# A change to a kernel

A Trainium2 kernel in raw Bass. Each change is traced through the code before it is run; then its result is given, and at the end why.

## The reference

~~~python
import numpy as np
import jax
import jax.numpy as jnp
def _softmax(x, axis=-1):
    return jax.nn.softmax(x, axis=axis)
def _gelu(x):
    return jax.nn.gelu(x, approximate=True)
def _silu(x):
    return jax.nn.silu(x)
def _sigmoid(x):
    return jax.nn.sigmoid(x)
def _layernorm(x, axis=-1, eps=1e-05):
    m = jnp.mean(x, axis=axis, keepdims=True)
    v = jnp.var(x, axis=axis, keepdims=True)
    return (x - m) / jnp.sqrt(v + eps)
def _scatter_add(tgt, idx, src, axis=0):
    return tgt.at[idx].add(src)
def _segment_sum(src, seg, n):
    return jax.ops.segment_sum(src, seg, n)
kernel_name = 'mk_adj_resnorm_d1_adj_r2_c579a3'
def setup_inputs(seed: int=0):
    np.random.seed(seed)
    _w = jnp.asarray
    def _rec_inputs():
        import jax
        import jax.numpy as jnp
        _gk = jax.random.key(seed)
        x = -0.0002928 + 1 * jax.random.normal(jax.random.fold_in(_gk, 1), (4096, 256), jnp.float32)
        _a = jax.random.bernoulli(jax.random.fold_in(_gk, 2), 0.00195312, (4096, 4096))
        _a = jnp.logical_or(_a, jnp.swapaxes(_a, -1, -2))
        _a = jnp.logical_or(_a, jnp.eye(4096, dtype=bool))
        _af = _a.astype(jnp.float32)
        _af = _af * jax.random.uniform(jax.random.fold_in(_gk, 3), (4096, 4096), jnp.float32, 0.05, 5.41998)
        adj = _af
        return (x, adj)
    x, adj = _rec_inputs()
    def _L0_gnn_setup():
        import jax, jax.numpy as jnp
        import numpy as np
        N = 4096
        D = 256
        EPS = 1e-12
        key = jax.random.key(seed)
        k1, k2 = jax.random.split(key)
        cur = jax.random.normal(k1, (N, D), dtype=jnp.float32)
        incidence_m = jax.random.normal(k2, (N, N), dtype=jnp.float32)
        return {'cur': cur, 'incidence_m': incidence_m}
    _L0_gnn_all = _L0_gnn_setup()
    _L0_gnn_in = {k: v for k, v in _L0_gnn_all.items() if k in ()}
    del _L0_gnn_all
    return {'x': x, 'adj': adj}
def reference(x, adj):
    import jax
    import jax.numpy as jnp
    def _L0_gnn_ref(cur, incidence_m):
        import jax, jax.numpy as jnp
        import numpy as np
        N = 4096
        D = 256
        EPS = 1e-12
        mask = incidence_m > 0
        head = jax.lax.stop_gradient(mask.astype(incidence_m.dtype))
        head = head / jnp.maximum(jnp.sqrt(jnp.sum(head * head, axis=-1, keepdims=True)), EPS)
        inc = incidence_m + head
        edge_fea = inc @ cur
        edge_degree = jnp.sum(inc, axis=-1, keepdims=True)
        return edge_fea / edge_degree
    x = _layernorm(x + _L0_gnn_ref(x, adj), axis=-1)
    return x
_drawn_inputs = setup_inputs
def setup_inputs(seed=0):
    import zlib
    import numpy as np
    out = dict(_drawn_inputs(seed))
    spreads = {}
    factors = {}
    for name, (base, spread) in spreads.items():
        noise = np.random.default_rng([zlib.crc32(name.encode()), seed]).standard_normal(out[name].shape)
        drawn = base * np.exp(spread * noise) if base else spread * noise
        out[name] = jnp.asarray(drawn.astype(out[name].dtype))
    for name, factor in factors.items():
        out[name] = (out[name] * factor).astype(out[name].dtype)
    return out
~~~

## The kernel

This version passes the check below.

~~~python
import concourse.bass as bass
from concourse import mybir
from contextlib import ExitStack
def gnn_resnorm_kernel(nc: bass.Bass, x: bass.AP, adj: bass.AP, out: bass.AP):
    fp32 = mybir.dt.float32
    fp32r = mybir.dt.float32r
    bf16 = mybir.dt.bfloat16
    ALU = mybir.AluOpType
    ACT = mybir.ActivationFunctionType
    P = 128
    N, D = x.shape
    TILES = N // P
    SQ = 32
    G = P // SQ
    COLS = N // G
    B = COLS // SQ
    NATIVE = 8
    SPLIT = B - NATIVE
    EPS = 1e-5
    SIGN_SCALE = 2.0 ** 60
    SIGN_BIAS = -2.0 ** -90
    SLOT = 16 * G
    adj_v = adj.rearrange("(t q r) (g c) -> t g r q c", q=G, r=SQ, g=G)
    x_v = x.rearrange("(g b j) d -> g j b d", g=G, j=SQ)
    x_rows = x.rearrange("(t p) d -> t p d", p=P)
    out_rows = out.rearrange("(t p) d -> t p d", p=P)
    ctx = ExitStack()
    with ctx:
        def sb(name, shape, dt):
            return ctx.enter_context(nc.sbuf_tensor(name, shape, dt))
        def pb(name, shape, dt):
            return ctx.enter_context(nc.psum_tensor(name, shape, dt))
        def sem(name):
            return ctx.enter_context(nc.semaphore(name))
        raw = sb("raw", [P, 2, G, COLS], fp32)
        inc = sb("inc", [P, G, COLS], fp32)
        incT = sb("incT", [P, 2, B, G, SQ], fp32)
        inc_hi = sb("inc_hi", [P, 2, SPLIT, G, SQ], fp32r)
        inc_lo = sb("inc_lo", [P, 2, SPLIT, G, SQ], fp32r)
        x_split = sb("x_split", [P, SPLIT, 2, D], fp32r)
        x_native = sb("x_native", [P, NATIVE, D], fp32)
        xres = sb("xres", [P, 2, D], fp32)
        sign_out = sb("sign_out", [P, COLS], bf16)
        sign_sum = sb("sign_sum", [P, 2, G], fp32)
        count = sb("count", [P, 2, G], fp32)
        norm = sb("norm", [P, 2, G], fp32)
        deg_part = sb("deg_part", [P, 2, G], fp32)
        half = sb("half", [P, G], fp32)
        quarter = sb("quarter", [P, 1], fp32)
        minus_half = sb("minus_half", [P, 1], fp32)
        sign_bias = sb("sign_bias", [P, 1], fp32)
        quad_sum = sb("quad_sum", [P, P], fp32)
        own_quarter = sb("own_quarter", [P, G], fp32)
        deg_pick = sb("deg_pick", [P, G], fp32)
        deg = sb("deg", [P, 1], fp32)
        rdeg = sb("rdeg", [P, 1], fp32)
        y_main = sb("y_main", [P, D], fp32)
        y = sb("y", [P, 2, D], fp32)
        stats = sb("stats", [P, 6], fp32)
        stats_seen = sb("stats_seen", [P, 1], fp32)
        mean_var = sb("mean_var", [P, 2, 2], fp32)
        var_eps = sb("var_eps", [P, 2], fp32)
        rstd = sb("rstd", [P, 2], fp32)
        result = sb("result", [P, 2, D], fp32)
        scaled = [pb(f"scaled{i}", [P, COLS], fp32) for i in range(2)]
        edge = [pb(f"edge{i}", [P, 512], fp32) for i in range(2)]
        count_ps = pb("count_ps", [P, 512], fp32)
        deg_ps = pb("deg_ps", [P, 512], fp32)
        raw_in = [[sem(f"raw_in{s}{q}") for q in range(G)] for s in range(2)]
        x_in = [sem(f"x_in{i}") for i in range(3)]
        x_native_in = sem("x_native_in")
        x_hi_ready = sem("x_hi_ready")
        x_hi_act_ready = sem("x_hi_act_ready")
        x_lo_ready = sem("x_lo_ready")
        xres_in = [sem(f"xres_in{s}") for s in range(2)]
        consts_ready = sem("consts_ready")
        const_step = sem("const_step")
        signs_ready = sem("signs_ready")
        count_summed = sem("count_summed")
        count_ready = sem("count_ready")
        norm_ready = sem("norm_ready")
        scaled_ready = sem("scaled_ready")
        inc_ready = sem("inc_ready")
        incT_ready = sem("incT_ready")
        hi_ready = sem("hi_ready")
        hi_pool_ready = sem("hi_pool_ready")
        lo_ready = sem("lo_ready")
        edge_ready = sem("edge_ready")
        deg_summed = sem("deg_summed")
        dve_step = sem("dve_step")
        y_ready = sem("y_ready")
        var_ready = sem("var_ready")
        rstd_ready = sem("rstd_ready")
        result_ready = sem("result_ready")
        stored = [sem(f"stored{s}") for s in range(2)]
        block = ctx.enter_context(nc.Block())
        PAIRS = TILES // 2
        XB = 8
        X_CHUNKS = SPLIT // XB
        ACT_HI = [0, 3]
        POOL_HI = [1, 2]
        STEPS = 5
        def x_stage(c):
            if c < 2:
                half_buf = incT[:, 1, :, :, :].rearrange("p b q j -> p (b q j)")[:, c * XB * D:(c + 1) * XB * D]
            else:
                half_buf = raw[:, 1, 0:2, :].rearrange("p q c -> p (q c)")
            return half_buf.rearrange("p (b d) -> p b d", d=D)
        def x_part(c, h):
            return x_split[:, XB * c:XB * (c + 1), h, :]
        def hi_of(s, q):
            return inc_hi[:, s, :, q, :]
        @block.sync
        def _(sp):
            def load_quarter(t, s, q, reuse):
                if reuse:
                    sp.wait_ge(inc_ready, G * t - 2 * G + q + 1)
                for g in range(G):
                    sp.dma_start(raw[SQ * g:SQ * (g + 1), s, q, :], adj_v[t, g, :, q, :]).then_inc(raw_in[s][q], 16)
            def load_residual(t, s, reuse):
                if reuse:
                    sp.wait_ge(y_ready, t - 1)
                sp.dma_start(xres[:, s, :], x_rows[t]).then_inc(xres_in[s], 16)
            def store(t, s):
                sp.wait_ge(result_ready, t + 1)
                sp.dma_start(out_rows[t], result[:, s, :]).then_inc(stored[s], 16)
            for q in range(G):
                load_quarter(0, 0, q, False)
            for g in range(G):
                sp.dma_start(x_native[SQ * g:SQ * (g + 1), :, :], x_v[g, :, SPLIT:B, :]).then_inc(x_native_in, 16)
            for c in range(X_CHUNKS):
                for g in range(G):
                    sp.dma_start(x_stage(c)[SQ * g:SQ * (g + 1)], x_v[g, :, XB * c:XB * (c + 1), :]).then_inc(x_in[c], 16)
            for q in (2, 3, 0, 1):
                if q == 0:
                    sp.wait_ge(x_lo_ready, X_CHUNKS)
                load_quarter(1, 1, q, False)
            for s in range(2):
                for q in range(G):
                    load_quarter(2 + s, s, q, True)
                load_residual(s, s, False)
            with sp.Fori(2, PAIRS) as u:
                for s in range(2):
                    t = 2 * u + s
                    for q in range(G):
                        load_quarter(t, s, q, True)
                    store(t - 4, s)
                    load_residual(t - 2, s, True)
            for s in range(2):
                store(TILES - 4 + s, s)
                load_residual(TILES - 2 + s, s, True)
            for s in range(2):
                store(TILES - 2 + s, s)
            for s in range(2):
                sp.wait_ge(stored[s], 16 * PAIRS)
        @block.scalar
        def _(act):
            def sign_quarter(t, s, u, q, first=False, reuse=True):
                act.wait_ge(raw_in[s][q], (u + 1) * SLOT)
                if not first:
                    act.wait_ge(signs_ready, G * t + q)
                if q == 0 and reuse:
                    act.wait_ge(count_summed, t - 1)
                nc.scalar.activation(sign_out[:, :], raw[:, s, q, :], ACT.Sign, scale=SIGN_SCALE,
                                     bias=sign_bias[:, 0:1], accum_out=sign_sum[:, s, q:q + 1]).then_inc(signs_ready, 1)
            def scale_quarter(t, s, q, reuse):
                if q == 0:
                    act.wait_ge(norm_ready, t + 1)
                if reuse or q >= 2:
                    act.wait_ge(inc_ready, G * t + q - 1)
                nc.scalar.mul(scaled[q % 2][:, :], raw[:, s, q, :], norm[:, s, q:q + 1]).then_inc(scaled_ready, 1)
            def round_quarter(t, s, q, reuse):
                if reuse:
                    act.wait_ge(edge_ready, t - 1)
                act.wait_ge(incT_ready, G * t + q + 1)
                nc.scalar.copy(hi_of(s, q), incT[:, s, 0:SPLIT, q, :]).then_inc(hi_ready, 1)
            act.wait_ge(consts_ready, 1)
            def tile(t, s, u, reuse_scaled=True, reuse_hi=True, signs1=True, signs2=True):
                if signs1:
                    sign_quarter(t + 1, 1 - s, u + s, 2)
                scale_quarter(t, s, 2, reuse_scaled)
                if signs1:
                    sign_quarter(t + 1, 1 - s, u + s, 3)
                round_quarter(t, s, 0, reuse_hi)
                scale_quarter(t, s, 3, reuse_scaled)
                if signs2:
                    sign_quarter(t + 2, s, u + 1, 0)
                    sign_quarter(t + 2, s, u + 1, 1)
                if signs1:
                    scale_quarter(t + 1, 1 - s, 0, True)
                    scale_quarter(t + 1, 1 - s, 1, True)
                round_quarter(t, s, 3, reuse_hi)
            for q in range(G):
                sign_quarter(0, 0, 0, q, first=(q == 0), reuse=False)
            scale_quarter(0, 0, 0, False)
            scale_quarter(0, 0, 1, False)
            for c in range(2, X_CHUNKS):
                act.wait_ge(x_in[c], SLOT)
                nc.scalar.copy(x_part(c, 0), x_stage(c)).then_inc(x_hi_act_ready, 1)
            sign_quarter(1, 1, 0, 0, reuse=False)
            sign_quarter(1, 1, 0, 1, reuse=False)
            tile(0, 0, 0, reuse_scaled=False, reuse_hi=False)
            tile(1, 1, 0, reuse_hi=False)
            with act.Fori(1, PAIRS - 1) as u:
                tile(2 * u, 0, u)
                tile(2 * u + 1, 1, u)
            tile(TILES - 2, 0, PAIRS - 1, signs2=False)
            tile(TILES - 1, 1, PAIRS - 1, signs1=False, signs2=False)
        @block.gpsimd
        def _(pool):
            nc.gpsimd.memset(quad_sum[:, :], 0.0).then_inc(const_step, 1)
            nc.gpsimd.memset(half[:, :], 0.5)
            nc.gpsimd.memset(minus_half[:, :], -0.5)
            nc.gpsimd.memset(sign_bias[:, :], SIGN_BIAS)
            nc.gpsimd.memset(own_quarter[:, :], 0.0).then_inc(const_step, 1)
            pool.wait_ge(const_step, 2)
            for g in range(G):
                v = quad_sum[:, :].rearrange("p (g j) -> p g j", g=G)
                nc.gpsimd.affine_select(out=v, in_=v, compare_op=ALU.not_equal, fill=0.5, base=-SQ * g,
                                        pattern=[[0, G], [-1, SQ]], channel_multiplier=1).then_inc(const_step, 1)
                pool.wait_ge(const_step, 3 + g)
            for g in range(G):
                last = nc.gpsimd.memset(own_quarter[SQ * g:SQ * (g + 1), g:g + 1], 2.0)
            last.then_inc(consts_ready, 1)
            def norm_of(t, s):
                pool.wait_ge(count_ready, t + 1)
                nc.gpsimd.tensor_tensor(norm[:, s, :], count[:, s, :], half[:, :], ALU.pow).then_inc(norm_ready, 1)
            def rstd_of(t, s):
                pool.wait_ge(var_ready, t + 1)
                nc.gpsimd.tensor_tensor(rstd[:, s:s + 1], var_eps[:, s:s + 1], minus_half[:, :],
                                        ALU.pow).then_inc(rstd_ready, 1)
            def round_quarter(t, s, q, reuse):
                if reuse:
                    pool.wait_ge(edge_ready, t - 1)
                pool.wait_ge(incT_ready, G * t + q + 1)
                nc.gpsimd.tensor_tensor(quarter[:, :], half[:, 0:1], half[:, 0:1], ALU.mult)
                nc.gpsimd.tensor_scalar(hi_of(s, q), incT[:, s, 0:SPLIT, q, :], 1.0, 1.0,
                                        ALU.mult, ALU.mult).then_inc(hi_pool_ready, 1)
            def low_quarter(t, s, q):
                if q in ACT_HI:
                    pool.wait_ge(hi_ready, len(ACT_HI) * t + ACT_HI.index(q) + 1)
                else:
                    pool.wait_ge(hi_pool_ready, len(POOL_HI) * t + POOL_HI.index(q) + 1)
                nc.gpsimd.tensor_tensor(inc_lo[:, s, :, q, :], incT[:, s, 0:SPLIT, q, :], hi_of(s, q).bitcast(fp32),
                                        ALU.subtract).then_inc(lo_ready, 1)
            norm_of(0, 0)
            def tile(t, s, reuse=True, more=True):
                low_quarter(t, s, 0)
                if more:
                    norm_of(t + 1, 1 - s)
                round_quarter(t, s, 1, reuse)
                low_quarter(t, s, 1)
                if reuse:
                    rstd_of(t - 2, s)
                round_quarter(t, s, 2, reuse)
                low_quarter(t, s, 2)
                low_quarter(t, s, 3)
            tile(0, 0, reuse=False)
            tile(1, 1, reuse=False)
            with pool.Fori(1, PAIRS - 1) as u:
                tile(2 * u, 0)
                tile(2 * u + 1, 1)
            tile(TILES - 2, 0)
            tile(TILES - 1, 1, more=False)
            for s in range(2):
                rstd_of(TILES - 2 + s, s)
        @block.vector
        def _(dve):
            def split_x(c):
                if c < 2:
                    dve.wait_ge(x_in[c], SLOT)
                    nc.vector.tensor_copy(x_part(c, 0), x_stage(c)).then_inc(x_hi_ready, 1)
                    dve.wait_ge(x_hi_ready, c + 1)
                else:
                    dve.wait_ge(x_hi_act_ready, c - 1)
                nc.vector.tensor_tensor(x_part(c, 1), x_stage(c), x_part(c, 0).bitcast(fp32),
                                        ALU.subtract).then_inc(x_lo_ready, 1)
            def count_of(t, s):
                dve.wait_ge(count_summed, t + 1)
                nc.vector.tensor_scalar(count[:, s, :], count_ps[:, 0:G], float(N // 2), 1.0,
                                        ALU.add, ALU.max).then_inc(count_ready, 1)
            def inc_quarter(t, s, q, reuse, reuse_deg):
                if reuse:
                    dve.wait_ge(incT_ready, G * t - G + q + 1)
                if reuse_deg and q == 0:
                    dve.wait_ge(deg_summed, t - 1)
                dve.wait_ge(scaled_ready, G * t + q + 1)
                nc.vector.scalar_tensor_tensor(inc[:, q, :], raw[:, s, q, :], 0.0, scaled[q % 2][:, :],
                                               ALU.is_gt, ALU.add,
                                               accum_out=deg_part[:, s, q:q + 1]).then_inc(inc_ready, 1)
            def transpose_quarter(t, s, q, reuse):
                if reuse:
                    dve.wait_ge(edge_ready, t - 1)
                dve.wait_ge(inc_ready, G * t + q + 1)
                nc.vector.transpose(incT[:, s, :, q, :],
                                    inc[:, q, :].rearrange("p (b j) -> p b j", j=SQ)).then_inc(incT_ready, 1)
            def residual(t, s, u):
                def step(ins, k):
                    ins.then_inc(dve_step, 1)
                def after(k):
                    dve.wait_ge(dve_step, STEPS * t + k)
                dve.wait_ge(deg_summed, t + 1)
                step(nc.vector.scalar_tensor_tensor(deg_pick[:, :], deg_ps[:, 0:G], 1.0, own_quarter[:, :],
                                                    ALU.mult, ALU.mult, accum_out=deg[:, :]), 1)
                yield
                after(1)
                step(nc.vector.reciprocal(rdeg[:, :], deg[:, :]), 2)
                yield
                dve.wait_ge(edge_ready, t + 1)
                dve.wait_ge(xres_in[s], 16 * (u + 1))
                after(2)
                step(nc.vector.scalar_tensor_tensor(y_main[:, :], edge[s][:, D:2 * D], rdeg[:, :], xres[:, s, :],
                                                    ALU.mult, ALU.add), 3)
                yield
                after(3)
                nc.vector.scalar_tensor_tensor(y[:, s, :], edge[s][:, 0:D], rdeg[:, :], y_main[:, :],
                                               ALU.mult, ALU.add).then_inc(y_ready, 1)
                yield
                dve.wait_ge(y_ready, t + 1)
                step(nc.vector.bn_stats(stats[:, :], y[:, s, :]), 4)
                yield
                after(4)
                nc.vector.tensor_copy(stats_seen[:, :], stats[:, 0:1])
                step(nc.vector.bn_aggr(mean_var[:, s, :], stats[:, :]), 5)
                yield
                after(5)
                nc.vector.tensor_scalar(var_eps[:, s:s + 1], mean_var[:, s, 1:2], EPS, None,
                                        ALU.add).then_inc(var_ready, 1)
                yield
            def normalise(t, s, u, reuse):
                dve.wait_ge(rstd_ready, t + 1)
                if reuse:
                    dve.wait_ge(stored[s], 16 * u)
                nc.vector.tensor_scalar(result[:, s, :], y[:, s, :], mean_var[:, s, 0:1], rstd[:, s:s + 1],
                                        ALU.subtract, ALU.mult).then_inc(result_ready, 1)
            def tile(t, s, u, reuse=True, before=True, reuse_slot=True, norm_before=True, reuse_result=True,
                     more=True, x_chunks=False):
                steps = residual(t - 2, s, u - 1) if before else iter(())
                inc_quarter(t, s, 0, reuse, before)
                next(steps, None)
                if norm_before:
                    normalise(t - 3, 1 - s, u - 2 + s, reuse_result)
                inc_quarter(t, s, 1, reuse, before)
                next(steps, None)
                if x_chunks:
                    split_x(2)
                transpose_quarter(t, s, 0, reuse_slot)
                next(steps, None)
                inc_quarter(t, s, 2, reuse, before)
                next(steps, None)
                if more:
                    count_of(t + 1, 1 - s)
                transpose_quarter(t, s, 1, reuse_slot)
                next(steps, None)
                inc_quarter(t, s, 3, reuse, before)
                next(steps, None)
                transpose_quarter(t, s, 2, reuse_slot)
                next(steps, None)
                transpose_quarter(t, s, 3, reuse_slot)
            split_x(0)
            split_x(1)
            count_of(0, 0)
            tile(0, 0, 0, reuse=False, before=False, reuse_slot=False, norm_before=False, x_chunks=True)
            tile(1, 1, 0, before=False, reuse_slot=False, norm_before=False)
            tile(2, 0, 1, norm_before=False)
            tile(3, 1, 1, reuse_result=False)
            tile(4, 0, 2, reuse_result=False)
            tile(5, 1, 2)
            with dve.Fori(3, PAIRS - 1) as u:
                tile(2 * u, 0, u)
                tile(2 * u + 1, 1, u)
            tile(TILES - 2, 0, PAIRS - 1)
            tile(TILES - 1, 1, PAIRS - 1, more=False)
            normalise(TILES - 3, 1, PAIRS - 2, True)
            for s in range(2):
                for _ in residual(TILES - 2 + s, s, PAIRS - 1):
                    pass
                normalise(TILES - 2 + s, s, PAIRS - 1, True)
        @block.tensor
        def _(pe):
            def sum_counts(t, s, reuse):
                pe.wait_ge(signs_ready, G * t + G)
                if reuse:
                    pe.wait_ge(count_ready, t)
                nc.tensor.matmul(count_ps[:, 0:G], quad_sum[:, :], sign_sum[:, s, :],
                                 start=True, stop=True).then_inc(count_summed, 1)
            def native_products(t, s, reuse, first):
                pe.wait_ge(incT_ready, G * t + G)
                if reuse:
                    pe.wait_ge(y_ready, t - 1)
                if first:
                    pe.wait_ge(x_native_in, 16 * G)
                for n in range(NATIVE):
                    nc.tensor.matmul(edge[s][:, 0:D], incT[:, s, SPLIT + n, :, :].rearrange("p q j -> p (q j)"),
                                     x_native[:, n, :], start=(n == 0), stop=False)
            def split_products(t, s, b0, b1, first):
                if b0 == 0:
                    pe.wait_ge(lo_ready, G * t + G)
                for b in range(b0, b1):
                    if first and b % XB == 0:
                        pe.wait_ge(x_lo_ready, b // XB + 1)
                    for c0, c1 in ((0, D), (D, 2 * D)) if b == 0 else ((0, 2 * D),):
                        nc.tensor.matmul(edge[s][:, c0:c1], inc_hi[:, s, b, :, :].rearrange("p q j -> p (q j)"),
                                         x_split[:, b, :, :].rearrange("p h d -> p (h d)")[:, c0:c1],
                                         start=False, stop=False)
                    last = nc.tensor.matmul(edge[s][:, D:2 * D], inc_lo[:, s, b, :, :].rearrange("p q j -> p (q j)"),
                                            x_split[:, b, 0, :], start=False, stop=(b == SPLIT - 1))
                if b1 == SPLIT:
                    last.then_inc(edge_ready, 1)
            def sum_degrees(t, s, reuse):
                if reuse:
                    pe.wait_ge(dve_step, STEPS * t - STEPS + 1)
                nc.tensor.matmul(deg_ps[:, 0:G], quad_sum[:, :], deg_part[:, s, :],
                                 start=True, stop=True).then_inc(deg_summed, 1)
            pe.wait_ge(consts_ready, 1)
            sum_counts(0, 0, False)
            sum_counts(1, 1, True)
            COUNTS_AT = 4
            DEGREES_AT = 14
            def tile(t, s, reuse=True, counts=True, first=False):
                native_products(t, s, reuse, first)
                split_products(t, s, 0, COUNTS_AT, first)
                if counts:
                    sum_counts(t + 2, s, True)
                split_products(t, s, COUNTS_AT, DEGREES_AT, first)
                sum_degrees(t, s, not first)
                split_products(t, s, DEGREES_AT, SPLIT, first)
            tile(0, 0, reuse=False, first=True)
            tile(1, 1, reuse=False)
            with pe.Fori(1, PAIRS - 1) as u:
                for s in range(2):
                    tile(2 * u + s, s)
            tile(TILES - 2, 0, counts=False)
            tile(TILES - 1, 1, counts=False)
_INS = ["x", "adj"]
def kernel(**inputs):
    import numpy as _np
    import concourse.bacc as _bacc
    from concourse import mybir as _mybir
    from concourse.bass_utils import run_bass_kernel_spmd as _run
    nc = _bacc.Bacc("TRN2", target_bir_lowering=False, num_devices=1)
    arrays, args = {}, []
    for name in _INS:
        a = _np.ascontiguousarray(inputs[name])
        arrays[f"in_{name}_dram"] = a
        args.append(nc.dram_tensor(f"in_{name}_dram", a.shape, _mybir.dt.from_np(a.dtype), kind="ExternalInput").ap())
    shape = inputs["x"].shape
    args.append(nc.dram_tensor("out_0_dram", shape, _mybir.dt.float32, kind="ExternalOutput").ap())
    gnn_resnorm_kernel(nc, *args)
    r = _run(nc, [arrays], core_ids=[0])
    return r.results[0]["out_0_dram"]
~~~

## The check

Each version is built for the chip and then run in the instruction-level simulator with its race detector on. The run must end, and the outputs must be finite and agree with the reference within bounds. A version can fail by a data race, a semaphore race, a deadlock, NaN or inf, wrong values, a read of memory that it has not written, or a refusal by the build. The simulator fills memory that was never written with NaN and refuses most reads of bytes that still belong to an earlier tile.

## Change 1, to the kernel above

~~~diff
--- before.py
+++ after.py
@@ -39,6 +39,7 @@
         inc_lo = sb("inc_lo", [P, 2, SPLIT, G, SQ], fp32r)
         x_split = sb("x_split", [P, SPLIT, 2, D], fp32r)
         x_native = sb("x_native", [P, NATIVE, D], fp32)
+        x_wait = sb("x_wait", [P, 8, D], fp32)
         xres = sb("xres", [P, 2, D], fp32)
         sign_out = sb("sign_out", [P, COLS], bf16)
         sign_sum = sb("sign_sum", [P, 2, G], fp32)
@@ -66,11 +67,12 @@
         edge = [pb(f"edge{i}", [P, 512], fp32) for i in range(2)]
         count_ps = pb("count_ps", [P, 512], fp32)
         deg_ps = pb("deg_ps", [P, 512], fp32)
-        raw_in = [[sem(f"raw_in{s}{q}") for q in range(G)] for s in range(2)]
-        x_in = [sem(f"x_in{i}") for i in range(3)]
+        raw_in = [[sem(f"raw_in{s}{h}") for h in range(2)] for s in range(2)]
+        x_in = [sem(f"x_in{i}") for i in range(2)]
         x_native_in = sem("x_native_in")
         x_hi_ready = sem("x_hi_ready")
-        x_hi_act_ready = sem("x_hi_act_ready")
+        x_hi_pool_ready = sem("x_hi_pool_ready")
+        x_lo_pool_ready = sem("x_lo_pool_ready")
         x_lo_ready = sem("x_lo_ready")
         xres_in = [sem(f"xres_in{s}") for s in range(2)]
         consts_ready = sem("consts_ready")
@@ -104,7 +106,7 @@
             if c < 2:
                 half_buf = incT[:, 1, :, :, :].rearrange("p b q j -> p (b q j)")[:, c * XB * D:(c + 1) * XB * D]
             else:
-                half_buf = raw[:, 1, 0:2, :].rearrange("p q c -> p (q c)")
+                return x_wait[:, :, :]
             return half_buf.rearrange("p (b d) -> p b d", d=D)
         def x_part(c, h):
             return x_split[:, XB * c:XB * (c + 1), h, :]
@@ -112,11 +114,12 @@
             return inc_hi[:, s, :, q, :]
         @block.sync
         def _(sp):
-            def load_quarter(t, s, q, reuse):
-                if reuse:
-                    sp.wait_ge(inc_ready, G * t - 2 * G + q + 1)
+            def load_half(t, s, h, reuse):
+                if reuse:
+                    sp.wait_ge(inc_ready, G * t - 2 * G + 2 * h + 2)
                 for g in range(G):
-                    sp.dma_start(raw[SQ * g:SQ * (g + 1), s, q, :], adj_v[t, g, :, q, :]).then_inc(raw_in[s][q], 16)
+                    sp.dma_start(raw[SQ * g:SQ * (g + 1), s, 2 * h:2 * h + 2, :],
+                                 adj_v[t, g, :, 2 * h:2 * h + 2, :]).then_inc(raw_in[s][h], 16)
             def load_residual(t, s, reuse):
                 if reuse:
                     sp.wait_ge(y_ready, t - 1)
@@ -124,26 +127,26 @@
             def store(t, s):
                 sp.wait_ge(result_ready, t + 1)
                 sp.dma_start(out_rows[t], result[:, s, :]).then_inc(stored[s], 16)
-            for q in range(G):
-                load_quarter(0, 0, q, False)
+            for h in range(2):
+                load_half(0, 0, h, False)
+            for g in range(G):
+                sp.dma_start(incT[SQ * g:SQ * (g + 1), 1, :, :, :].rearrange("p b q j -> p (b q j)"),
+                             x_v[g, :, 0:2 * XB, :]).then_inc(x_in[0], 16)
             for g in range(G):
                 sp.dma_start(x_native[SQ * g:SQ * (g + 1), :, :], x_v[g, :, SPLIT:B, :]).then_inc(x_native_in, 16)
-            for c in range(X_CHUNKS):
-                for g in range(G):
-                    sp.dma_start(x_stage(c)[SQ * g:SQ * (g + 1)], x_v[g, :, XB * c:XB * (c + 1), :]).then_inc(x_in[c], 16)
-            for q in (2, 3, 0, 1):
-                if q == 0:
-                    sp.wait_ge(x_lo_ready, X_CHUNKS)
-                load_quarter(1, 1, q, False)
-            for s in range(2):
-                for q in range(G):
-                    load_quarter(2 + s, s, q, True)
+            for h in range(2):
+                load_half(1, 1, h, False)
+            for g in range(G):
+                sp.dma_start(x_wait[SQ * g:SQ * (g + 1), :, :], x_v[g, :, 2 * XB:SPLIT, :]).then_inc(x_in[1], 16)
+            for s in range(2):
+                for h in range(2):
+                    load_half(2 + s, s, h, True)
                 load_residual(s, s, False)
             with sp.Fori(2, PAIRS) as u:
                 for s in range(2):
                     t = 2 * u + s
-                    for q in range(G):
-                        load_quarter(t, s, q, True)
+                    for h in range(2):
+                        load_half(t, s, h, True)
                     store(t - 4, s)
                     load_residual(t - 2, s, True)
             for s in range(2):
@@ -156,7 +159,7 @@
         @block.scalar
         def _(act):
             def sign_quarter(t, s, u, q, first=False, reuse=True):
-                act.wait_ge(raw_in[s][q], (u + 1) * SLOT)
+                act.wait_ge(raw_in[s][q // 2], (u + 1) * SLOT)
                 if not first:
                     act.wait_ge(signs_ready, G * t + q)
                 if q == 0 and reuse:
@@ -192,14 +195,23 @@
                 round_quarter(t, s, 3, reuse_hi)
             for q in range(G):
                 sign_quarter(0, 0, 0, q, first=(q == 0), reuse=False)
+            def split_x_hi(c):
+                act.wait_ge(x_in[c // 2], SLOT)
+                nc.scalar.copy(x_part(c, 0), x_stage(c)).then_inc(x_hi_ready, 1)
             scale_quarter(0, 0, 0, False)
             scale_quarter(0, 0, 1, False)
-            for c in range(2, X_CHUNKS):
-                act.wait_ge(x_in[c], SLOT)
-                nc.scalar.copy(x_part(c, 0), x_stage(c)).then_inc(x_hi_act_ready, 1)
-            sign_quarter(1, 1, 0, 0, reuse=False)
-            sign_quarter(1, 1, 0, 1, reuse=False)
-            tile(0, 0, 0, reuse_scaled=False, reuse_hi=False)
+            split_x_hi(1)
+            scale_quarter(0, 0, 2, False)
+            scale_quarter(0, 0, 3, False)
+            round_quarter(0, 0, 0, False)
+            for q in range(G):
+                sign_quarter(1, 1, 0, q, reuse=False)
+            round_quarter(0, 0, 3, False)
+            scale_quarter(1, 1, 0, True)
+            scale_quarter(1, 1, 1, True)
+            split_x_hi(2)
+            sign_quarter(2, 0, 1, 0)
+            sign_quarter(2, 0, 1, 1)
             tile(1, 1, 0, reuse_hi=False)
             with act.Fori(1, PAIRS - 1) as u:
                 tile(2 * u, 0, u)
@@ -244,9 +256,14 @@
                 nc.gpsimd.tensor_tensor(inc_lo[:, s, :, q, :], incT[:, s, 0:SPLIT, q, :], hi_of(s, q).bitcast(fp32),
                                         ALU.subtract).then_inc(lo_ready, 1)
             norm_of(0, 0)
-            def tile(t, s, reuse=True, more=True):
+            pool.wait_ge(x_in[0], SLOT)
+            nc.gpsimd.tensor_scalar(x_part(0, 0), x_stage(0), 1.0, 1.0, ALU.mult, ALU.mult).then_inc(x_hi_pool_ready, 1)
+            pool.wait_ge(x_hi_pool_ready, 1)
+            nc.gpsimd.tensor_tensor(x_part(0, 1), x_stage(0), x_part(0, 0).bitcast(fp32),
+                                    ALU.subtract).then_inc(x_lo_pool_ready, 1)
+            def tile(t, s, reuse=True, more=True, first=False):
                 low_quarter(t, s, 0)
-                if more:
+                if more and not first:
                     norm_of(t + 1, 1 - s)
                 round_quarter(t, s, 1, reuse)
                 low_quarter(t, s, 1)
@@ -255,7 +272,9 @@
                 round_quarter(t, s, 2, reuse)
                 low_quarter(t, s, 2)
                 low_quarter(t, s, 3)
-            tile(0, 0, reuse=False)
+                if first:
+                    norm_of(t + 1, 1 - s)
+            tile(0, 0, reuse=False, first=True)
             tile(1, 1, reuse=False)
             with pool.Fori(1, PAIRS - 1) as u:
                 tile(2 * u, 0)
@@ -266,13 +285,8 @@
                 rstd_of(TILES - 2 + s, s)
         @block.vector
         def _(dve):
-            def split_x(c):
-                if c < 2:
-                    dve.wait_ge(x_in[c], SLOT)
-                    nc.vector.tensor_copy(x_part(c, 0), x_stage(c)).then_inc(x_hi_ready, 1)
-                    dve.wait_ge(x_hi_ready, c + 1)
-                else:
-                    dve.wait_ge(x_hi_act_ready, c - 1)
+            def split_x_lo(c):
+                dve.wait_ge(x_hi_ready, c)
                 nc.vector.tensor_tensor(x_part(c, 1), x_stage(c), x_part(c, 0).bitcast(fp32),
                                         ALU.subtract).then_inc(x_lo_ready, 1)
             def count_of(t, s):
@@ -334,7 +348,7 @@
                 nc.vector.tensor_scalar(result[:, s, :], y[:, s, :], mean_var[:, s, 0:1], rstd[:, s:s + 1],
                                         ALU.subtract, ALU.mult).then_inc(result_ready, 1)
             def tile(t, s, u, reuse=True, before=True, reuse_slot=True, norm_before=True, reuse_result=True,
-                     more=True, x_chunks=False):
+                     more=True, x_chunk=None):
                 steps = residual(t - 2, s, u - 1) if before else iter(())
                 inc_quarter(t, s, 0, reuse, before)
                 next(steps, None)
@@ -342,26 +356,28 @@
                     normalise(t - 3, 1 - s, u - 2 + s, reuse_result)
                 inc_quarter(t, s, 1, reuse, before)
                 next(steps, None)
-                if x_chunks:
-                    split_x(2)
+                if x_chunk == 2:
+                    split_x_lo(2)
+                    dve.wait_ge(x_lo_pool_ready, 1)
                 transpose_quarter(t, s, 0, reuse_slot)
                 next(steps, None)
                 inc_quarter(t, s, 2, reuse, before)
                 next(steps, None)
-                if more:
+                transpose_quarter(t, s, 1, reuse_slot)
+                if more and x_chunk != 1:
                     count_of(t + 1, 1 - s)
-                transpose_quarter(t, s, 1, reuse_slot)
                 next(steps, None)
                 inc_quarter(t, s, 3, reuse, before)
                 next(steps, None)
                 transpose_quarter(t, s, 2, reuse_slot)
                 next(steps, None)
                 transpose_quarter(t, s, 3, reuse_slot)
-            split_x(0)
-            split_x(1)
+                if x_chunk == 1:
+                    split_x_lo(1)
+                    count_of(t + 1, 1 - s)
             count_of(0, 0)
-            tile(0, 0, 0, reuse=False, before=False, reuse_slot=False, norm_before=False, x_chunks=True)
-            tile(1, 1, 0, before=False, reuse_slot=False, norm_before=False)
+            tile(0, 0, 0, reuse=False, before=False, reuse_slot=False, norm_before=False, x_chunk=1)
+            tile(1, 1, 0, before=False, reuse_slot=False, norm_before=False, x_chunk=2)
             tile(2, 0, 1, norm_before=False)
             tile(3, 1, 1, reuse_result=False)
             tile(4, 0, 2, reuse_result=False)
@@ -398,7 +414,10 @@
                     pe.wait_ge(lo_ready, G * t + G)
                 for b in range(b0, b1):
                     if first and b % XB == 0:
-                        pe.wait_ge(x_lo_ready, b // XB + 1)
+                        if b == 0:
+                            pe.wait_ge(x_lo_pool_ready, 1)
+                        else:
+                            pe.wait_ge(x_lo_ready, b // XB)
                     for c0, c1 in ((0, D), (D, 2 * D)) if b == 0 else ((0, 2 * D),):
                         nc.tensor.matmul(edge[s][:, c0:c1], inc_hi[:, s, b, :, :].rearrange("p q j -> p (q j)"),
                                          x_split[:, b, :, :].rearrange("p h d -> p (h d)")[:, c0:c1],
~~~

### Trace

**Step 1. The diff, hunk by hunk.**
- `x_wait` is new, [128, 8, 256] fp32.
- `raw_in` becomes 2x2 and `x_in` has two entries. `x_hi_act_ready` goes; `x_hi_pool_ready` and `x_lo_pool_ready` come.
- `x_stage(2)` moves from `raw[:, 1, 0:2]` to `x_wait`.
- sync: `load_half` replaces `load_quarter`; x chunks 0 and 1 arrive by one DMA per g into `incT[:, 1]`; the wait on `x_lo_ready` before loading tile 1 is removed.
- scalar: `sign_quarter` indexes `q // 2`; `tile(0, ...)` is unrolled by hand, with `split_x_hi(1)` and `split_x_hi(2)`.
- gpsimd: splits chunk 0; `norm_of(1)` moves to the end of tile 0.
- vector: `split_x_lo(1)` ends tile 0 and `split_x_lo(2)` sits in tile 1; `count_of` follows transpose 1.
- tensor: chunk waits are split between pool and vector.

**Step 2. Space.** Per partition in bytes: raw 32768, inc 16384, incT 32768, inc_hi 24576, inc_lo 24576, x_split 49152, x_native 8192, x_wait 8192, xres 2048, sign_out 2048. That is 200704. The small tensors through `result` add 5888, giving 206592. The Trainium skill puts usable space near 208 KiB, 212992 bytes. About 6 KiB remains. PSUM is unchanged at 4+2+1+1 = 8 banks, and there are fewer semaphores.

**Step 3. Half loads.** Does each half post SLOT = 64? Four DMAs of 16 go to `raw_in[s][h]`, so 64 per tile. The shapes are [32, 2, 1024] on both sides, since `adj_v` is `t g r q c`. The reuse wait is `G*t - 2*G + 2*h + 2`: tile 2 needs 2 then 4, tile 3 needs 6 then 8, tile 31 needs 118 then 120. Each equals tile t-2's incs of quarters 2h and 2h+1. Those incs follow scale, which follows sign, whose wait took the previous 64. Two fills of one semaphore therefore never overlap, and sign's `(u + 1) * SLOT` means a full landing. The sign calls use u=0 for tiles 0 and 1, and u=1 for tile 2, which waits for 128. They agree.

**Step 4. The x DMA.** The destination is `incT[32g:32g+32, 1]` flattened to [32, 4096]; the source is `x_v[g, :, 0:16, :]`, [32, 16, 256]. Both hold 4096 elements per partition in order b, d, so `x_stage(0)` and `x_stage(1)` read the right bytes. Does a build rule demand equal ranks? No printed line decides it. The Trainium skill reports DMAs completing with the two sides' dims split differently, in DRAM-to-DRAM copies, so the transfer itself is expressible. Each partition of the destination stays inside its row. This remains a small build risk.

**Step 5. Staging in `incT[:, 1]` against tile 1's transposes.** Transpose (1, q) writes every b, so it overwrites both chunks. Which readers must finish?
- Pool's hi and lo of chunk 0: vector runs `dve.wait_ge(x_lo_pool_ready, 1)` immediately before `transpose_quarter(1, 1, 0)`, and pool passed `x_hi_pool_ready` before the lo.
- Scalar's hi of chunk 1: vector waited `x_hi_ready >= 1` at the end of tile 0.
- Vector's own lo of chunk 1 reads long before the write: `transpose_quarter(1, 1, 0)` waits `inc_ready >= 5`, which comes from vector's inc (1,0), issued after that lo.

The load itself is behind `x_in[0] >= 64`, waited by pool and scalar. All readers are covered.

**Step 6. Removed wait and `x_wait`.** The old `sp.wait_ge(x_lo_ready, X_CHUNKS)` protected chunk 2 in `raw[:, 1, 0:2]`. That staging is gone, so tile 1 may load at once. `x_wait` is written only by the four DMAs on `x_in[1]`; scalar waits `x_in[c // 2]` = `x_in[1]`, and vector reads it after `x_hi_ready >= 2`. Nothing later overwrites it.

**Step 7. Who publishes x_split to PE?** At b=0, `x_lo_pool_ready >= 1` covers pool's hi and lo. At b=8, `x_lo_ready >= 1` is vector's chunk 1, after scalar's hi. At b=16, `x_lo_ready >= 2` is chunk 2. Each counter has one producer.

The pool instructions use fp32 stage input and fp32r output, SBUF only, the same form as `round_quarter` and `low_quarter`. A core reads its own partitions, and the hi-to-lo dependency has a semaphore wait.

**Step 8. Scalar's hand-unrolled start.** Its order is signs 0-3 of tile 0, scale (0,0), (0,1), hi of chunk 1, scale (0,2) after inc 1, scale (0,3) after inc 2, round (0,0), signs of tile 1, round (0,3), scale (1,0) after inc 3, scale (1,1) after inc 4, hi of chunk 2, signs (2,0), (2,1). Every call of the former `tile(0)` appears once. The `scaled` banks are reused after the inc that read them: (0,2) after inc 1, (1,0) after inc 3. `sign_sum[:, 0]` for tile 2 waits `count_summed >= 1`.

**Step 9. Is there a cycle at the start?** Vector in tile 0 needs only scaled 1-4 and then `x_hi_ready >= 1`; scalar supplies these before waiting on incT 4. Vector's `count_of(1)` needs `count_summed >= 2`, from PE's prelude after signs 8, which scalar issues before round (0,3). Pool's `norm_of(1)` comes after low 3, needing `hi_ready >= 2` from round (0,3). That precedes scale (1,0), so norm 2 arrives.

Vector in tile 1: incs 0 and 1 use scaled 5 and 6; `split_x_lo(2)` uses hi of chunk 2, right after scale (1,1). inc (1,2) needs scaled 7, which scalar issues after sign (2,2) and inc 5. `count_of(2)` needs PE's `sum_counts(2)`: signs 12, `count_ready >= 2` and lo 4, all reachable. inc (1,3) needs scaled 8, behind round (1,0), needing incT 5, which transpose (1,0) has already given. No cycle.

**Step 10. Steady state.** `count_of(t+1)` now follows transpose (t,1). That transpose needs `edge_ready >= t-1`, already demanded by transpose (t,0). PE's `sum_counts(t+1)` in tile t-1 needs sign (t+1,3), issued after scale (t,2), which needs inc 4t+1, earlier on vector. Loads of half 1 of tile t+1 need inc 4t, all of tile t-1. Half 0 of tile t+2 needs inc 4t+2, available before scalar reaches that sign. Taking t=10: 40 and 42. The last tile has `more=False`, so no count is left over. The number of `next(steps, None)` calls is unchanged.

**Step 11. Buffer reuse after the moves.** `norm[:, 0]` for tile 2 is written after count 2, after sign (2,3), which follows scale (0,3) on scalar. `count_ps` is rewritten only after `count_ready >= t`. Both hold.

**Step 12. Weighing.** No fault was found. The riskiest new access is staging in `incT[:, 1]` against tile 1's transpose, closed by `dve.wait_ge(x_lo_pool_ready, 1)` with `dve.wait_ge(x_hi_ready, c)`. The residual doubt is the rank difference in the x DMA. The forecast is a pass.

Verdict before the run: it passes the check (chance of passing: 82 in 100).

### Result

The version passed the check.

## Why change 1 passed

A near version deadlocked:

~~~text
DeadlockException: Deadlock detected!
simulate(): machine quiescent with 27 timeline(s) still parked — deadlock:
  core 0 I-1300: parked on SemWait { wait: SyncWait { sync_type: semaphore, id: 124, ant_name: Some("lo_ready"), wait_mode: sem_ge_imm, wait_value: Some(8), wait_reg: None }, receive_overhead_ns: 29 }
  core 0 I-1666: parked on SemWait { wait: SyncWait { sync_type: semaphore, id: 120, ant_name: Some("inc_ready"), wait_mode: sem_ge_reg, wait_value: None, wait_reg: Some("SP_tmp_111") }, receive_overhead_ns: 0 }
[cut]
~~~

From that version to this one:

~~~diff
--- before.py
+++ after.py
@@ -262,7 +262,7 @@
             nc.gpsimd.tensor_tensor(x_part(0, 1), x_stage(0), x_part(0, 0).bitcast(fp32),
                                     ALU.subtract).then_inc(x_lo_pool_ready, 1)
-            def tile(t, s, reuse=True, more=True):
+            def tile(t, s, reuse=True, more=True, first=False):
                 low_quarter(t, s, 0)
-                if more and reuse:
+                if more and not first:
                     norm_of(t + 1, 1 - s)
                 round_quarter(t, s, 1, reuse)
@@ -273,7 +273,7 @@
                 low_quarter(t, s, 2)
                 low_quarter(t, s, 3)
-                if not reuse:
+                if first:
                     norm_of(t + 1, 1 - s)
-            tile(0, 0, reuse=False)
+            tile(0, 0, reuse=False, first=True)
             tile(1, 1, reuse=False)
             with pool.Fori(1, PAIRS - 1) as u:
~~~

The place most exposed is Pool's late `norm_of` at start-up. In tile 0 it stands after `low_quarter(t, s, 3)`, which waits for `hi_ready` 2. That is safe because the scalar engine's hand-written start issues `round_quarter(0, 0, 3, False)` before `scale_quarter(1, 1, 0, True)`, which waits for `norm_ready` 2.

Tile 1 on the scalar engine still uses `tile(1, 1, 0, reuse_hi=False)`. There `scale_quarter(t + 1, 1 - s, 0, True)`, waiting for `norm_ready` 3, precedes `round_quarter(t, s, 3, reuse_hi)`, which gives `hi_ready` 4. So `norm_of(2, 0)` must come before Pool's `low_quarter(1, 1, 3)`. `if more and not first:` puts it after `low_quarter(1, 1, 0)`.

The near version tested `reuse`, which is also False for tile 1, so `norm_of(2, 0)` moved to the end: Pool waits for `hi_ready` 4, the scalar engine for `norm_ready` 3. The eighth `lo_ready` increment never comes, which matches I-1300 parked on `lo_ready` 8, tile 1's `G * t + G`. The `inc_ready` wait of I-1666 is likely the sync queue's next load. The Pool and scalar waits are not in the printed part of the message. The deciding rule comes from the code: in-order streams joined by semaphore waits must not form a cycle.

On a chip. No chip run of this version is shown, and a pass in the simulator leaves that open.

The trace in hindsight. Step 9 decided it: it found that round (0,3) "precedes scale (1,0), so norm 2 arrives". One sentence of step 4 is false: the Trainium skill (DMA: Bandwidth & Descriptors) lists the DRAM-to-DRAM copies "with the two sides' dims split differently" among runs that timed out because of too many descriptors, not among runs that completed, so it gave this DMA no support. Its "No cycle" rests on less than it needs, since it stops at round (1,0) and never follows scale (2,0), which waits for `norm_ready` 3 ahead of round (1,3). Pool's early `norm_of(2, 0)` closes that, and there the near version deadlocked. Recounts agree: 206592 bytes, load waits 118 and 120 for tile 31, 40 and 42 at t=10. The result settles step 4's doubt: the builder took the DMA with different ranks.

To carry over. When a start-up tile is reordered on one engine, replay each later tile that still uses the old order on its partner. A flag such as `reuse=False` that also covers tile 1 must not select an order that only tile 0's partner supports.
